# A change to a kernel

A Trainium2 kernel in Tile for eight cores. Each change is traced through the code before it is run; then its result is given, and at the end why.

## The inputs

From the reference program:

~~~python
kernel_name = 'mk_audio_tower_d1_tok_audfeat256_r4_5776eb'
~~~

The reference program's inputs, by name, type and shape, before any split over the cores:

~~~text
x: bfloat16 [8, 750, 64]
L0_tok_w_real: bfloat16 [64, 64, 16]
L0_tok_w_imag: bfloat16 [64, 64, 16]
L0_tok_phases: bfloat16 [16]
L0_attn_W_ih_0: bfloat16 [256, 64]
L0_attn_W_hh_0: bfloat16 [256, 256]
L0_attn_b_ih_0: bfloat16 [256]
L0_attn_b_hh_0: bfloat16 [256]
L0_attn_W_ih_1: bfloat16 [256, 256]
L0_attn_W_hh_1: bfloat16 [256, 256]
L0_attn_b_ih_1: bfloat16 [256]
L0_attn_b_hh_1: bfloat16 [256]
L0_attn_fc_w: bfloat16 [64, 256]
L0_attn_fc_b: bfloat16 [64]
L0_ffn_w1s: bfloat16 [255, 64]
L0_ffn_b1s: bfloat16 [255]
L0_ffn_w2s: bfloat16 [255, 64, 64]
L0_ffn_b2s: bfloat16 [255, 64]
~~~

## The kernel

This version passes the check below.

~~~python
import itertools
import concourse.bass as bass
import concourse.tile as tile
from concourse import mybir
from concourse.masks import make_identity
F32, BF, F16, I32 = mybir.dt.float32, mybir.dt.bfloat16, mybir.dt.float16, mybir.dt.int32
A = mybir.AluOpType
AF = mybir.ActivationFunctionType
AX = mybir.AxisListType
ET = mybir.EngineType
L, C, CP = 12, 62, 63
WARM = 14
TOL = 2.0 ** -9
NT = 6
PIECES = ((0, 2), (2, 4), (4, 5), (5, 6))
def input_shard_spec():
    return {"x": (("core_a", "core_b", "hbm"), None, None)}
def kernel(tc, ins, outs):
    nc = tc.nc
    out = outs[0]
    g = lambda n: ins["L0_" + n][tuple(slice(None) for _ in ins["L0_" + n].shape)]
    x = ins["x"][:, :, :]
    mm = nc.tensor.matmul
    with tc.sbuf_pool(name="const", bufs=1) as cp:
        T = lambda shape, dt, name: cp.tile(shape, dt, name=name)
        idb = T([128, 128], BF, "idb")
        idh = T([128, 128], F16, "idh")
        I2 = T([128, 64], F16, "I2")
        warm = T([128, 512], BF, "warm")
        xx = T([128, 832], BF, "xx")
        xe = T([128, 384], BF, "xe")
        xT = T([128, NT, 132], BF, "xT")
        ph = T([128, 16], BF, "ph")
        off = T([128, 1], F32, "off")
        w2 = T([128, 64, 16], BF, "w2")
        w2r = T([128, 16, 64], BF, "w2r")
        wT = T([128, 8, 128], F16, "wT")
        Wst = T([128, 3, 2, 256], BF, "Wst")
        WT = T([128, 3, 2, 256], BF, "WT")
        U0s = T([128, 2, 64], BF, "U0s")
        U0 = T([66, 256], BF, "U0")
        b1 = T([128, 256], BF, "b1")
        fcs = T([64, 256], BF, "fcs")
        fcT = T([128, 2, 64], BF, "fcT")
        fcb = T([128, 64], BF, "fcb")
        w1s = T([128, 2, 64], BF, "w1s")
        w1T = T([128, 256], BF, "w1T")
        fb1 = T([128, 2], BF, "fb1")
        pb1 = T([128, 2], F32, "pb1")
        nb1 = T([128, 1], F32, "nb1")
        fb2 = T([128, 2, 64], BF, "fb2")
        W2 = [T([128, 8 << e, 64], BF, f"W2_{e}") for e in range(4)]
        W2t = T([128, 8, 64], BF, "W2t")
        ones = T([128, 128], BF, "ones")
        onec = T([128, 1], BF, "onec")
        eps = T([128, 1], F32, "eps")
        Pm = T([128, 256], BF, "Pm")
        Jm = T([128, 127], BF, "Jm")
        Iq = T([128, 2, 256], BF, "Iq")
        Sel = T([128, 2, 23], BF, "Sel")
        cur = [T([128, 2, 64], F16, f"cur{i}") for i in range(2)]
        cur2 = [T([128, 2, 64], F16, f"curb{i}") for i in range(2)]
        h = T([128, NT, 64], F32, "h")
        h2 = T([128, NT, 64], F32, "h2")
        zT = T([66, NT, 128], F16, "zT")
        zT2 = T([66, NT, 128], F16, "zT2")
        H0 = T([128, L, 2, CP], F16, "H0")
        H1 = T([128, 2, NT, 128], F16, "H1")
        Esv = T([128, 2, 2, C], F16, "Esv")
        res = T([128, NT, 64], BF, "res")
        ev = [T([128, 8, (b - a) * 64], BF, f"ev{a}") for a, b in PIECES]
        flag = T([1, 1], I32, "flag")
        mv = T([128, NT, 2], F32, "mv")
        rs = T([128, NT], F32, "rs")
        nm = T([128, NT], F32, "nm")
        z2 = T([128, NT, 64], F32, "z2")
        zz = T([128, NT, 128], F16, "zz")
        zzT = T([128, NT, 128], F16, "zzT")
        ccT = T([128, NT, 128], BF, "ccT")
        ab = T([128, NT, 256], F32, "ab")
        gl = T([128, NT, 256], F32, "gl")
        zd = T([128, NT, 128], F16, "zd")
        PmR = T([128, 9, 128], BF, "PmR")
        GG = T([128, NT, 23], F32, "GG")
        GT = T([128, NT, 2, 128], BF, "GT")
        Ak = [T([128, 9, 128], F16, f"Ak{i}") for i in range(2)]
        Y = [T([128, 23, 64], BF, f"Y{i}") for i in range(2)]
        YU = [T([128, 8, 64], BF, f"YU{i}") for i in range(2)]
        nc.vector.memset(warm[:], 0.0)
        nc.vector.memset(off[0:64], 0.25)
        nc.vector.memset(off[64:128], 0.5)
        nc.vector.memset(xe[:], 0.0)
        nc.vector.memset(xT[:, :, 62:64], 0.0)
        nc.vector.memset(xT[:, :, 126:132], 0.0)
        nc.vector.memset(b1[:], 0.0)
        nc.vector.memset(fcb[:], 0.0)
        nc.vector.memset(fb1[:], 0.0)
        nc.vector.memset(w1s[:, 1, :], 0.0)
        nc.vector.memset(fb2[:, 1, :], 0.0)
        make_identity(nc, idb[:])
        xd = lambda o, dims: bass.AP(tensor=x.tensor, offset=o, ap=dims)
        row = lambda n: g(n).unsqueeze(0)
        load = nc.sync.dma_start
        load(out=ph[:], in_=g("tok_phases").partition_broadcast(128))
        load(out=w2[0:64], in_=g("tok_w_real"))
        load(out=w2[64:128], in_=g("tok_w_imag"))
        for b in range(2):
            load(out=xx[62 * b:62 * b + 62, :], in_=xd(64 * b, [[768, 62], [1, 832]]))
        for b in range(2):
            w = 384 - 64 * b
            load(out=xe[b:b + 1, 0:w], in_=xd((744 + b) * 64, [[w, 1], [1, w]]))
        load(out=U0s[:], in_=g("attn_W_ih_0").rearrange("(m p) k -> p m k", p=128))
        for i, n in enumerate(("W_hh_0", "W_ih_1", "W_hh_1")):
            load(out=Wst[:, i], in_=g("attn_" + n).rearrange("(m p) k -> p m k", p=128))
        load(out=U0[64:65, :], in_=row("attn_b_ih_0"))
        load(out=U0[65:66, :], in_=row("attn_b_hh_0"))
        load(out=b1[0:1, :], in_=row("attn_b_ih_1"))
        load(out=b1[1:2, :], in_=row("attn_b_hh_1"))
        load(out=fcs[:], in_=g("attn_fc_w")[:, :])
        load(out=fcb[0:1, :], in_=row("attn_fc_b"))
        load(out=w1s[:, 0], in_=g("ffn_w1s")[0:128, :])
        load(out=w1s[0:127, 1], in_=g("ffn_w1s")[128:255, :])
        load(out=fb1[:, 0:1], in_=g("ffn_b1s")[0:128].unsqueeze(1))
        load(out=fb1[0:127, 1:2], in_=g("ffn_b1s")[128:255].unsqueeze(1))
        w2s = g("ffn_w2s")
        for hh in range(2):
            pt = slice(64 * hh, 64 * hh + 64)
            for q, a, n in ((0, 0, 1), (1, 1 + hh, 1), (2, 3 + 2 * hh, 2), (4, 7 + 4 * hh, 4)):
                load(out=W2t[pt, q:q + n], in_=w2s[a:a + n].rearrange("f d o -> d f o"))
        load(out=fb2[:, 0], in_=g("ffn_b2s")[0:128, :])
        load(out=fb2[0:127, 1], in_=g("ffn_b2s")[128:255, :])
        for e in range(4):
            n = 2 ** e
            base = 16 * n - 1
            for hh in range(2):
                v = w2s[base + hh * 8 * n:base + (hh + 1) * 8 * n].rearrange("f d o -> d f o")
                load(out=W2[e][hh * 64:hh * 64 + 64], in_=v)
        def constants():
            nc.gpsimd.memset(zT[64:66, :, :], 1.0)
            nc.gpsimd.memset(eps[:], 1e-5)
            nc.gpsimd.memset(ones[:], 1.0)
            nc.gpsimd.memset(H0[:, L - 1, :, 0:1], 0.0)
            nc.gpsimd.memset(H1[:].rearrange("p k i (b c) -> p (k i b) c", b=2)[:, :, 62:64], 0.0)
            nc.gpsimd.memset(onec[:], 1.0)
        def path_constants():
            nc.gpsimd.memset(Iq[:], 0.0)
            for q in range(2):
                nc.gpsimd.tensor_copy(Iq[:, q, 128 * q:128 * q + 128], idb[:])
            nc.gpsimd.memset(Pm[:, 0:1], 0.0)
            nc.gpsimd.memset(Pm[:, 255:256], -1.0)
            nc.gpsimd.tensor_tensor(Jm[:], idb[:, 0:127], idb[:, 127:128].to_broadcast([128, 127]), A.subtract)
            for lv in range(7):
                n = 2 ** lv
                ch = Pm[:, 2 * n - 1:4 * n - 1].rearrange("p (n s) -> p n s", s=2)
                par = Pm[:, n - 1:2 * n - 1]
                nc.gpsimd.tensor_tensor(ch[:, :, 0], par, idb[:, n - 1:2 * n - 1], A.subtract)
                nc.gpsimd.tensor_tensor(ch[:, :, 1], par, Jm[:, n - 1:2 * n - 1], A.add)
            for hh in range(2):
                half = slice(64 * hh, 64 * hh + 64)
                nc.gpsimd.tensor_copy(PmR[:, 0:8, half], Pm[:, 15 + 8 * hh:23 + 8 * hh].unsqueeze(2).to_broadcast([128, 8, 64]))
                nc.gpsimd.tensor_copy(PmR[:, 8:9, half], Pm[:, 1 + hh:2 + hh].unsqueeze(2).to_broadcast([128, 1, 64]))
        def newton_rstd(r, var, pool, w):
            v = pool.tile([128, w], F32, name="nv", tag=f"nw{w}", bufs=3)
            a = pool.tile([128, w], F32, name="na", tag=f"nb{w}", bufs=3)
            yield nc.vector.tensor_scalar(v[:], var, 1e-5, 0.5, A.add, A.mult)
            yield nc.vector.tensor_scalar(r.bitcast(I32), v[:].bitcast(I32), -0.5, 1593272584.0, A.mult, A.add)
            for c in (1.50087896, 1.50000057):
                yield nc.vector.tensor_tensor(a[:], r, r, A.mult)
                yield nc.vector.tensor_tensor(a[:], a[:], v[:], A.mult)
                yield nc.vector.scalar_tensor_tensor(r, a[:], c, r, A.subtract, A.mult)
        with tc.psum_pool(name="pre", bufs=2, reuse_waits="tile") as pre, tc.sbuf_pool(name="sp", bufs=1) as sp:
            ptile = lambda shape, dt, name: pre.tile(shape, dt, name=name, tag="pre", bufs=2)
            slot = lambda j: (j + 1) % NT
            p1 = tc.psum_pool(name="p1", bufs=1, reuse_waits="tile")
            pp = p1.__enter__()
            with tc.manual_schedule(engines={ET.PE, ET.Activation, ET.DVE, ET.Pool}):
                ttile = lambda shape, dt, name: pp.tile(shape, dt, name=name, tag="t", bufs=2)
                pw = [pp.tile([128, 4, 64], F32, name="pw", tag="pw", bufs=2) for _ in range(2)]
                phcs = {}
                pwm = ttile([128, 512], F32, "pwm")
                def dummy(n):
                    for _ in range(n):
                        mm(pwm[:], lhsT=warm[:, 0:128], rhs=warm[:], start=True, stop=True)
                dummy(8)
                INV, MAGIC = 0.15915494309189535, 12582912.0
                u = sp.tile([128, 16], F32, name="u")
                kf = sp.tile([128, 16], F32, name="kf")
                cs = sp.tile([128, 16], F32, name="cs")
                chl = sp.tile([128, 2, 16], F16, name="chl")
                Dg = sp.tile([128, 2, 16, 64], F16, name="Dg")
                nc.vector.tensor_copy(idh[:], idb[:])
                nc.vector.tensor_tensor(I2[:], idb[:, 0:64], idb[:, 64:128], A.add)
                nc.vector.tensor_scalar(u[:], ph[:], INV, off[:], A.mult, A.add)
                nc.vector.tensor_scalar(kf[:], u[:], MAGIC, MAGIC, A.add, A.subtract)
                nc.vector.tensor_sub(u[:], u[:], kf[:])
                nc.scalar.activation(cs[:], u[:], AF.Sin, scale=6.2831850)
                nc.scalar.preload_act_table(AF.Sqrt)
                for q in range(2):
                    nc.scalar.copy(w2r[:, 8 * q:8 * q + 8], w2[:, :, 8 * q:8 * q + 8].rearrange("p c k -> p k c"))
                def diag(eng, hl, q):
                    k = slice(8 * q, 8 * q + 8)
                    eng.tensor_tensor(Dg[:, hl, k], I2[:].unsqueeze(1).to_broadcast([128, 8, 64]),
                                      chl[:, hl, k].unsqueeze(2).to_broadcast([128, 8, 64]), A.mult)
                px = ttile([128, NT, 128], BF, "px")
                for r in range(NT):
                    nc.tensor.transpose(px[:, r, 0:124], xx[0:124, 128 * r:128 * r + 128], idb[0:124, 0:124])
                pe = ptile([128, 3, 128], BF, "pe")
                for r in range(3):
                    nc.tensor.transpose(pe[:, r], xe[:, 128 * r:128 * r + 128], idb[:])
                def xput(copy, r0, r1):
                    copy(xT[:, r0:r1, 0:128].rearrange("p r (b c) -> p r b c", b=2)[:, :, :, 0:62],
                         px[:, r0:r1, 0:124].rearrange("p r (b c) -> p r b c", b=2))
                nc.vector.tensor_copy(chl[:, 0], cs[:])
                nc.vector.tensor_sub(chl[:, 1], cs[:], chl[:, 0])
                diag(nc.gpsimd, 1, 1)
                diag(nc.vector, 0, 0)
                diag(nc.vector, 1, 0)
                diag(nc.vector, 0, 1)
                xput(nc.scalar.copy, 0, 3)
                xput(nc.vector.tensor_copy, 3, 6)
                nc.vector.tensor_copy(xT[:, 0:3, 0:128].rearrange("p r (b c) -> p r b c", b=2)[:, :, :, 62:63],
                                      pe[:, :, 0:2].unsqueeze(3))
                constants()
                def wtrans(i, copy):
                    pwt = ttile([128, 2, 256], BF, "pwt")
                    for k in range(2):
                        for m in range(2):
                            nc.tensor.transpose(pwt[:, k, m * 128:m * 128 + 128], Wst[:, i, m, k * 128:k * 128 + 128], idb[:])
                    copy(WT[:, i], pwt[:])
                for q in range(2):
                    for t in range(2):
                        for m in range(4):
                            k = 8 * q + 2 * m + t
                            for hl in range(2):
                                mm(pw[q][64 * t:64 * t + 64, m], lhsT=w2r[:, k], rhs=Dg[:, hl, k],
                                   start=(m == 0 and hl == 0), stop=(hl == 1), skip_group_check=True)
                    ms = slice(4 * q, 4 * q + 4)
                    nc.scalar.copy(wT[:, ms, 0:64], pw[q][:])
                    nc.vector.tensor_sub(wT[:, ms, 64:128], pw[q][:], wT[:, ms, 0:64])
                pu = ptile([64, 256], BF, "pu")
                for m in range(2):
                    nc.tensor.transpose(pu[:, m * 128:m * 128 + 128], U0s[:, m], idb[:])
                nc.scalar.copy(U0[0:64, :], pu[:])
                wtrans(0, nc.scalar.copy)
                wtrans(1, nc.vector.tensor_copy)
                mv1 = sp.tile([128, NT, 2], F32, name="mv1")
                rs1 = sp.tile([128, NT], F32, name="rs1")
                st1 = sp.tile([128, NT, 6], F32, name="st1")
                xc = sp.tile([128, NT, 64], F32, name="xc")
                z1 = sp.tile([128, NT, 64], F16, name="z1")
                groups = ((0, 1), (1, 2), (2, 3), (3, 4), (4, 6))
                def conv(j, halves=(0, 1)):
                    v = slot(j)
                    a, b = next(x for x in groups if x[0] <= v < x[1])
                    if a not in phcs:
                        pool, tag = (pre, "pre") if a == 4 else (pp, "pw" if a == 1 else "phc")
                        phcs[a] = pool.tile([128, b - a, 64], F32, name="phc", tag=tag, bufs=2)
                    for m in range(4 * halves[0], 4 * halves[-1] + 4):
                        d, r = divmod(j + m, 6)
                        for hl in range(2):
                            mm(phcs[a][:, v - a], lhsT=xT[:, r, d:d + 128], rhs=wT[:, m, 64 * hl:64 * hl + 64],
                               start=(m == 0 and hl == 0 and v == a), stop=(m == 7 and hl == 1), skip_group_check=True)
                def bn(a, b):
                    for v in range(a, b):
                        yield nc.vector.bn_stats(out=st1[:, v], in_=phcs[a][:, v - a])
                    for v in range(a, b):
                        yield nc.vector.bn_aggr(out=mv1[:, v], in_=st1[:, v])
                def center(a, b):
                    yield nc.vector.tensor_tensor(xc[:, a:b], phcs[a][:], mv1[:, a:b, 0:1].to_broadcast([128, b - a, 64]), A.subtract)
                def scale(a, b):
                    yield nc.vector.tensor_tensor(z1[:, a:b], xc[:, a:b], rs1[:, a:b].unsqueeze(2).to_broadcast([128, b - a, 64]), A.mult)
                def keep(a, b):
                    nc.vector.tensor_copy(h[:, a:b], phcs[a][:])
                def zput(a, b):
                    pz = ptile([64, 3, 128], F16, "pz")
                    for v in range(a, b):
                        nc.tensor.transpose(pz[:, v - a], z1[:, v], idh[:])
                    nc.vector.tensor_copy(zT[0:64, a:b, :], pz[:, 0:b - a])
                def newton(mvj, r, eng):
                    v = sp.tile([128, 1], F32, name="nv", tag="nv1", bufs=3)
                    a = sp.tile([128, 1], F32, name="na", tag="na1", bufs=3)
                    yield eng.tensor_scalar(v[:], mvj[:, 1:2], 1e-5, 0.5, A.add, A.mult)
                    yield eng.tensor_scalar(r.bitcast(I32), v[:].bitcast(I32), -0.5, 1593272584.0, A.mult, A.add)
                    for c in (1.50087896, 1.50000057):
                        yield eng.tensor_scalar(a[:], v[:], r, r, A.mult, A.mult)
                        yield eng.tensor_scalar(r, a[:], c, r, A.subtract, A.mult)
                def run(*gens):
                    gens = list(gens)
                    while gens:
                        gens = [x for x in gens if next(x, None) is not None]
                conv(5)
                wtrans(2, nc.scalar.copy)
                run(bn(0, 1))
                nc.scalar.activation(rs1[:, 0:1], mv1[:, 0, 1:2], AF.Sqrt, bias=eps[:])
                nc.scalar.preload_act_table(AF.Gelu)
                run(center(0, 1))
                conv(0)
                b1s = bn(1, 2)
                next(b1s)
                keep(0, 1)
                next(b1s)
                nc.vector.reciprocal(rs1[:, 0:1], rs1[:, 0:1])
                n1 = newton_rstd(rs1[:, 1:2], mv1[:, 1, 1:2], sp, 1)
                next(n1)
                run(scale(0, 1))
                conv(1)
                run(itertools.islice(n1, 3), bn(2, 3))
                run(newton(mv1[:, 2], rs1[:, 2:3], nc.gpsimd))
                path_constants()
                conv(2)
                zput(0, 1)
                n3 = itertools.chain(bn(3, 4), newton_rstd(rs1[:, 3:4], mv1[:, 3, 1:2], sp, 1))
                run(n1, itertools.chain(center(1, 2), itertools.islice(n3, 2), center(2, 3)))
                run(scale(1, 2))
                keep(1, 2)
                run(itertools.islice(n3, 2))
                conv(3)
            def late_weights():
                pf = ptile([128, 2, 64], BF, "pf")
                for k in range(2):
                    nc.tensor.transpose(pf[:, k], fcs[:, k * 128:k * 128 + 128], idb[0:64, 0:64])
                nc.vector.tensor_copy(fcT[:], pf[:])
                p1 = ptile([64, 256], BF, "p1t")
                for m in range(2):
                    nc.tensor.transpose(p1[:, m * 128:m * 128 + 128], w1s[:, m], idb[:])
                nc.vector.tensor_copy(w1T[0:64, :], p1[:])
                nc.vector.tensor_copy(w1T[64:128, :], p1[:])
                nc.vector.memset(nb1[:], -3.0e38)
                nc.vector.tensor_copy(pb1[:], fb1[:])
                nc.vector.tensor_scalar(nb1[0:127], fb1[0:127, 0:1], -1.0, None, A.mult)
                for q in range(2):
                    for b, a, w in ((1, 1, 1), (2, 3, 2), (4, 7, 4)):
                        nc.vector.tensor_tensor(Sel[:, q, b:b + w], Iq[:, q, a:a + w], Iq[:, q, a + w:a + 2 * w], A.add)
                    nc.vector.tensor_copy(Sel[:, q, 0:1], Iq[:, q, 0:1])
                    for e in range(4):
                        w = 2 ** e
                        with nc.allow_low_precision("sums of zeros and a one"):
                            nc.vector.tensor_reduce(Sel[:, q, 7 + w:7 + 2 * w], Iq[:, q, 16 * w - 1:32 * w - 1].rearrange("p (m q) -> p q m", q=w),
                                                    AX.X, A.add)
            def zv(l):
                return zT[:, slot(l // 2), 64 * (l % 2):64 * (l % 2) + C]
            def h1(l, k=slice(None)):
                if l < 0:
                    return H1[:, k, NT - 1, 63:63 + C]
                return H1[:, k, l // 2, 64 * (l % 2):64 * (l % 2) + C]
            def h0(l, k):
                return H0[:, l, k, 1:1 + C] if l >= 0 else H0[:, L - 1, k, 0:C]
            class Steps:
                def __init__(self, pool):
                    self.pool, self.p0, self.p1 = pool, {}, {}
                def u0(self, i, l, last=False):
                    ps = self.p0[i] = self.pool.tile([128, 2, C], F32, name="ps0", tag="t", bufs=2)
                    for m in range(2):
                        mm(ps[:, m], lhsT=U0[:, m * 128:m * 128 + 128], rhs=zv(l), start=(m == 0), stop=(last and m == 1), skip_group_check=True)
                def hh0(self, i, l):
                    for k in range(2):
                        for m in range(2):
                            mm(self.p0[i][:, m], lhsT=WT[:, 0, k, m * 128:m * 128 + 128], rhs=h0(l - 1, k), start=False, stop=(k == 1), skip_group_check=True)
                def tanh0(self, i, l):
                    nc.scalar.activation(H0[:, l, :, 1:1 + C], self.p0.pop(i)[:], AF.Tanh)
                def b1(self, i):
                    ps = self.p1[i] = self.pool.tile([128, 2, C], F32, name="ps1", tag="pw", bufs=2)
                    for m in range(2):
                        mm(ps[:, m], lhsT=b1[:, m * 128:m * 128 + 128], rhs=ones[:, 0:C], start=(m == 0), stop=False, skip_group_check=True)
                def ih1(self, i, l, last=False):
                    for k in range(2):
                        for m in range(2):
                            mm(self.p1[i][:, m], lhsT=WT[:, 1, k, m * 128:m * 128 + 128], rhs=h0(l, k), start=False, stop=(last and k == 1), skip_group_check=True)
                def hh1(self, i, l):
                    for k in range(2):
                        for m in range(2):
                            mm(self.p1[i][:, m], lhsT=WT[:, 2, k, m * 128:m * 128 + 128], rhs=h1(l - 1, k), start=False, stop=(k == 1), skip_group_check=True)
                def tanh1(self, i, l):
                    nc.scalar.activation(h1(l), self.p1.pop(i)[:], AF.Tanh)
            def fc(j):
                po = ptile([128, 64], F32, "po")
                for k in range(2):
                    mm(po[:], lhsT=H1[:, k, j], rhs=fcT[:, k], start=(k == 0), stop=False)
                mm(po[:], lhsT=ones[:], rhs=fcb[:], start=False, stop=True)
                yield nc.vector.tensor_add(h2[:, j], h[:, slot(j)], po[:])
                st = sp.tile([128, 6], F32, name="bnst", tag="bnst", bufs=6)
                yield nc.vector.bn_stats(out=st[:], in_=h2[:, j])
                yield nc.vector.bn_aggr(out=mv[:, j], in_=st[:])
            def normal(j):
                for dst in (zz[:, j, 0:64], z2[:, j]):
                    yield nc.vector.tensor_scalar(dst, h2[:, j], mv[:, j, 0:1], rs[:, j:j + 1], A.subtract, A.mult)
                yield low(j) or True
            def fc_pool(j):
                run(fc(j))
                fc_pool_rest(j)
            def touch(pool, weights):
                pw = pool.tile([1, 8], F32, name="touch", tag="phc", bufs=2)
                for w in weights:
                    mm(pw[:], lhsT=onec[:], rhs=w[:, 0:8, 0], start=True, stop=True)
            def fc_pool_rest(j):
                run(newton(mv[:, j], rs[:, j:j + 1], nc.gpsimd))
                shift(j, nc.gpsimd)
            def shift(j, eng):
                eng.tensor_scalar(nm[:, j:j + 1], mv[:, j, 0:1], rs[:, j:j + 1], -1.0, A.mult, A.mult)
            def normal_act(j):
                for dst in (zz[:, j, 0:64], z2[:, j]):
                    nc.scalar.activation(dst, h2[:, j], AF.Identity, bias=nm[:, j:j + 1], scale=rs[:, j:j + 1])
            def low(j):
                nc.vector.tensor_sub(zz[:, j, 64:128], z2[:, j], zz[:, j, 0:64])
            def ztr(j, eng=nc.scalar.copy):
                pz = ptile([128, 128], F16, "pz2")
                nc.tensor.transpose(pz[:], zz[:, j], idh[:])
                eng(zzT[:, j], pz[:])
                for hh in range(2):
                    eng(zd[64 * hh:64 * hh + 64, j], pz[0:64])
            def score(j):
                pS = ptile([128, 2, 128], F32, "pS")
                for q in range(2):
                    mm(pS[:, q], lhsT=w1T[:, 128 * q:128 * q + 128], rhs=zzT[:, j], start=(q == 0), stop=(q == 1), skip_group_check=True)
                nc.vector.tensor_scalar(ccT[:, j], pS[:, 0], nb1[:], None, A.is_gt)
                return pS
            def magnitude(j, pS, q):
                nc.scalar.activation(ab[:, j, 128 * q:128 * q + 128], pS[:, q], AF.Abs, bias=pb1[:, q:q + 1])
            def gelu(j):
                nc.scalar.activation(gl[:, j], ab[:, j], AF.Gelu)
            def scored(j):
                pS = score(j)
                for q in range(2):
                    magnitude(j, pS, q)
                gelu(j)
            def masked(j, a, b, pool, tag="pa"):
                pa = pool.tile([128, 4, 128], F32, name="pa", tag=tag, bufs=2)
                for s in range(a, b):
                    mm(pa[:, s - a], lhsT=PmR[:, s], rhs=ccT[:, j], start=(s == a), stop=(s == b - 1), skip_group_check=True)
                nc.vector.scalar_tensor_tensor(Ak[j % 2][:, a:b], pa[:, 0:b - a], -0.5,
                                               zd[:, j].unsqueeze(1).to_broadcast([128, b - a, 128]), A.is_gt, A.mult)
            def onpath(j):
                pq = ptile([128, 2, 128], F32, "pq")
                for q in range(2):
                    mm(pq[:, q], lhsT=Pm[:, 128 * q:128 * q + 128], rhs=ccT[:, j], start=(q == 0), stop=(q == 1), skip_group_check=True)
                return pq
            def gated(j, pq):
                nc.vector.scalar_tensor_tensor(GT[:, j].rearrange("p q t -> p (q t)"), pq[:].rearrange("p q t -> p (q t)"), -0.5, gl[:, j],
                                               A.is_gt, A.mult)
            def gates(j):
                pgg = ptile([128, 23], F32, "pgg")
                for q in range(2):
                    mm(pgg[:], lhsT=GT[:, j, q], rhs=Sel[:, q], start=(q == 0), stop=(q == 1))
                nc.scalar.copy(GG[:, j], pgg[:])
            def ysum(j, py):
                for q in range(2):
                    mm(py[:, j], lhsT=GT[:, j, q], rhs=fb2[:, q], start=(j == 0 and q == 0), stop=False, skip_group_check=True)
                for src, n in ((YU[j % 2], 4 if j < NT - 1 else 8), (Y[j % 2][:, 15:23], 0 if j < NT - 1 else 8)):
                    for q in range(n):
                        mm(py[:, j], lhsT=idb[:], rhs=src[:, q], start=False, stop=False, skip_group_check=True)
                nc.vector.tensor_add(res[:, j], h2[:, j], py[:, j])
            class Experts:
                def __init__(self, j, pool, fill):
                    self.j, self.pool, self.fill, self.pt = j, pool, fill, None
                def bank(self):
                    return self.pool.tile([128, 8, 64], F32, name="pt", tag="pt", bufs=3)
                def slip(self, k):
                    for fn in self.fill.get(k, ()):
                        fn()
                def gate(self, pt, q0, w):
                    j = self.j
                    nc.vector.tensor_tensor(Y[j % 2][:, q0:q0 + w], pt[:, 0:w], GG[:, j, q0:q0 + w].unsqueeze(2).to_broadcast([128, w, 64]), A.mult)
                def upper(self):
                    Yj, Uj, Aj = Y[self.j % 2], YU[self.j % 2], Ak[self.j % 2]
                    pt = self.bank()
                    mm(pt[:], lhsT=Aj[:, 8], rhs=W2t[:], start=True, stop=True)
                    self.slip(0)
                    top, pt = pt, self.bank()
                    for s in range(8):
                        for e in range(3):
                            n = 1 << e
                            mm(pt[:, n - 1:2 * n - 1], lhsT=Aj[:, s], rhs=W2[e][:, s * n:(s + 1) * n],
                               start=(s == 0 and e == 0), stop=(s == 7), skip_group_check=True)
                        if s % 2:
                            self.slip(1 + s // 2)
                        if s == (1 if self.j else 3):
                            self.gate(top, 0, 8)
                    self.gate(pt, 8, 7)
                    nc.gpsimd.tensor_tensor(Uj[:, 0:7], Yj[:, 0:7], Yj[:, 8:15], A.add)
                    nc.gpsimd.tensor_copy(Uj[:, 7:8], Yj[:, 7:8])
                def leaves(self, a, b):
                    Yj, Uj, Aj = Y[self.j % 2], YU[self.j % 2], Ak[self.j % 2]
                    if self.pt is None:
                        self.pt = self.bank()
                    for s in range(a, b):
                        mm(self.pt[:], lhsT=Aj[:, s], rhs=W2[3][:, s * 8:(s + 1) * 8], start=(s == 0), stop=(s == 7), skip_group_check=True)
                        if s < 7:
                            self.slip(5 + s)
                    if b == 8:
                        self.gate(self.pt, 15, 8)
                        if self.j < NT - 1:
                            nc.gpsimd.tensor_tensor(Uj[:], Uj[:], Yj[:, 15:23], A.add)
                            nc.gpsimd.tensor_tensor(Uj[:, 0:4], Uj[:, 0:4], Uj[:, 4:8], A.add)
                        self.slip(12)
            with tc.manual_schedule(engines={ET.PE, ET.Activation, ET.DVE, ET.Pool}):
                n = L + WARM
                ls = [(-WARM + i) % L for i in range(n)]
                st = Steps(pp)
                st.u0(0, ls[0], last=True)
                for i in range(n + 1):
                    if i < n:
                        l = ls[i]
                        if i > 0:
                            st.hh0(i, l)
                        st.tanh0(i, l)
                        if l == L - 1 and WARM - L <= i < n - 1:
                            nc.vector.tensor_copy(Esv[:, 0], H0[:, L - 1, :, 1:1 + C])
                    if i > 0:
                        l = ls[i - 1]
                        st.ih1(i - 1, l, last=(i == 1))
                        if i == WARM + 3:
                            run(fc(0))
                            run(newton(mv[:, 0], rs[:, 0:1], nc.vector))
                            run(normal(0))
                        if i > 1:
                            st.hh1(i - 1, l)
                        st.tanh1(i - 1, l)
                        if l == L - 1 and WARM - L <= i - 1 < n - 1:
                            nc.vector.tensor_copy(Esv[:, 1], h1(L - 1))
                    if i == 0:
                        conv(4)
                        zput(1, 2)
                        n4 = itertools.chain(bn(4, 6), newton_rstd(rs1[:, 4:6], mv1[:, 4:6, 1], sp, 2))
                        run(itertools.islice(n3, 3), itertools.islice(n4, 2))
                        run(scale(2, 3))
                        run(n3, itertools.islice(n4, 2), center(3, 4))
                        run(itertools.islice(n4, 1))
                    if i == 2:
                        zput(2, 3)
                        run(scale(3, 4))
                        run(itertools.islice(n4, 3), center(4, 6))
                        keep(2, 3)
                    if i == 4:
                        zput(3, 4)
                        run(n4)
                        run(scale(4, 6))
                        keep(3, 4)
                        keep(4, 6)
                    if i == 6:
                        zput(4, 6)
                    if i + 1 < n:
                        st.u0(i + 1, ls[i + 1])
                    if i < n:
                        st.b1(i)
                    if i == 8:
                        late_weights()
                    k = i - (WARM + 3)
                    if k == 2:
                        run(fc(1))
                        n1 = newton_rstd(rs[:, 1:2], mv[:, 1, 1:2], sp, 1)
                    if k == 5:
                        ztr(0, nc.vector.tensor_copy)
                        run(itertools.islice(n1, 3))
                    if k == 6:
                        pS = score(0)
                        run(itertools.islice(n1, 3))
                        f2 = fc(2)
                        run(itertools.islice(f2, 1))
                    if k == 7:
                        magnitude(0, pS, 0)
                        masked(0, 8, 9, pp, "phc")
                        run(n1, f2)
                        fc_pool_rest(2)
                        masked(0, 0, 4, pp, "phc")
                        shift(1, nc.vector)
                    if k == 8:
                        magnitude(0, pS, 1)
                        gelu(0)
                        masked(0, 4, 8, pp, "phc")
                    if i in (10, 15):
                        touch(pp, (W2t,) if i == 10 else W2[0:2])
                pq = onpath(0)
                gated(0, pq)
                normal_act(1)
                low(1)
                D = sp.tile([128, 2, 2, C], F32, name="D")
                dm = sp.tile([128, 1], F32, name="dm")
                di = sp.tile([128, 1], BF, name="di")
                ends = (H0[:, L - 1, :, 1:1 + C], h1(L - 1))
                nc.vector.tensor_sub(D[:, 0], ends[0], Esv[:, 0])
                nc.vector.tensor_sub(D[:, 1], ends[1], Esv[:, 1])
                def spread():
                    nc.vector.tensor_reduce(dm[:], D[:].rearrange("p a b c -> p (a b c)"), AX.X, A.max, apply_absolute_value=True)
                    nc.vector.tensor_scalar(di[:], dm[:], TOL, None, A.is_gt)
                def verdict():
                    pd = ptile([1, 1], F32, "pd")
                    mm(pd[:], lhsT=di[:], rhs=onec[:], start=True, stop=True)
                    nc.vector.tensor_copy(flag[:], pd[:])
                p1.__exit__(None, None, None)
                with tc.psum_pool(name="p4", bufs=1, reuse_waits="tile") as pp:
                    py = pp.tile([128, NT, 64], F32, name="py")
                    def filling(j):
                        f = {k: [] for k in range(13)}
                        add = lambda k, fn, *args: f[k].append(lambda: fn(*args))
                        if j + 1 < NT:
                            add(1, scored, j + 1)
                            add(3, masked, j + 1, 8, 9, pp)
                            add(3, masked, j + 1, 0, 4, pp)
                            f[4].append(lambda: gated(j + 1, onpath(j + 1)))
                            add(6, masked, j + 1, 4, 8, pp)
                            add(8, gates, j + 1)
                        if j + 2 < NT:
                            add(7, normal_act, j + 2)
                            add(8, low, j + 2)
                            add(11, ztr, j + 2)
                        if j + 3 < NT:
                            add(9, fc_pool, j + 3)
                        if j > 0:
                            add(10, ysum, j - 1, py)
                        return f
                    def first(again=False):
                        f = {k: [] for k in range(13)}
                        add = lambda k, fn, *args: f[k].append(lambda: fn(*args))
                        add(2, gates, 0)
                        add(2, ztr, 1)
                        add(3, scored, 1)
                        if not again:
                            add(4, spread)
                        add(5, masked, 1, 8, 9, pp)
                        add(5, masked, 1, 0, 4, pp)
                        f[6].append(lambda: gated(1, onpath(1)))
                        add(7, normal_act, 2)
                        if not again:
                            add(7, verdict)
                        add(8, low, 2)
                        add(11, fc_pool, 3)
                        add(11, masked, 1, 4, 8, pp)
                        add(12, gates, 1)
                        add(12, ztr, 2)
                        t = Experts(0, pp, f)
                        t.upper()
                        return t
                    t0 = first()
                    t0.leaves(0, 6)
                    bad = nc.values_load(flag[:], min_val=0, max_val=128)
                    with tc.If(bad > 0):
                        nc.vector.tensor_copy(cur[0][:, :, 1:63], H0[:, L - 1, :, 0:C])
                        nc.vector.tensor_copy(cur[1][:, :, 1:63], h1(-1))
                        nc.vector.tensor_copy(zT2[:, 0:5], zT[:, 1:6])
                        nc.vector.tensor_copy(zT2[:, 5:6], zT[:, 0:1])
                        with tc.For_i(0, C, 1):
                            with tc.For_i(0, L, 1) as l:
                                ps = [ptile([128, 2, C], F32, f"ps{i}") for i in range(2)]
                                zl = zT2[:].rearrange("p i t -> p (i t)")[:, bass.ds(l * 64, C)]
                                for i in range(2):
                                    for m in range(2):
                                        mw = slice(m * 128, m * 128 + 128)
                                        if i == 0:
                                            mm(ps[0][:, m], lhsT=U0[:, mw], rhs=zl, start=(m == 0), stop=False, skip_group_check=True)
                                        else:
                                            mm(ps[1][:, m], lhsT=b1[:, mw], rhs=ones[:, 0:C], start=(m == 0), stop=False, skip_group_check=True)
                                        for w, r in (((0, 0),), ((1, 0), (2, 1)))[i]:
                                            for k in range(2):
                                                mm(ps[i][:, m], lhsT=WT[:, w, k, mw], rhs=cur[r][:, k, 1:63], start=False,
                                                   stop=(k == 1 and w != 1), skip_group_check=True)
                                    nc.scalar.activation(cur[i][:, :, 1:63], ps[i][:], AF.Tanh)
                                nc.vector.tensor_copy(H1[:].rearrange("p k i t -> p k (i t)")[:, :, bass.ds(l * 64, C)], cur[1][:, :, 1:63])
                            for i in range(2):
                                nc.vector.tensor_copy(cur2[i][:, :, 1:62], cur[i][:, :, 1:62])
                                nc.vector.tensor_copy(cur[i][:, :, 2:63], cur2[i][:, :, 1:62])
                                nc.vector.memset(cur[i][:, :, 1:2], 0.0)
                        for j in range(2):
                            run(fc(j))
                            run(newton(mv[:, j], rs[:, j:j + 1], nc.vector))
                            run(normal(j))
                        ztr(0)
                        fc_pool(2)
                        scored(0)
                        masked(0, 8, 9, pp)
                        masked(0, 0, 4, pp)
                        masked(0, 4, 8, pp)
                        gated(0, onpath(0))
                        first(True)
                        t0.leaves(0, 6)
                    t0.leaves(6, 8)
                    for j in range(1, NT):
                        t = Experts(j, pp, filling(j))
                        t.upper()
                        t.leaves(0, 8)
                    ysum(NT - 1, py)
            with tc.collective(replica_groups=[list(range(8))], shared_outs=[e[:] for e in ev], sems=len(PIECES)) as c:
                for i, (a, b) in enumerate(PIECES):
                    inc = c.remote_dma_broadcast_einops(ev[i][:], res[:, a:b].rearrange("p j o -> p (j o)"), remote_sem=c.sems[i],
                                                        repeat="R p f -> S p R f")
                    c.wait_inc(c.sems[i], inc, acquire=[ev[i][:]])
            for i, (a, b) in enumerate(PIECES):
                for j in range(a, b):
                    for bb in range(2):
                        w = C if 2 * j + bb < 3 else C - 1
                        dst = bass.AP(tensor=out[:, :, :].tensor, offset=(2 * j + bb) * 64, ap=[[768, w], [735 * 64, 8], [1, 64]])
                        eng = nc.scalar if i == len(PIECES) - 1 and bb else nc.sync
                        eng.dma_start(out=dst, in_=ev[i][64 * bb:64 * bb + w, :, 64 * (j - a):64 * (j - a) + 64])
~~~

## The check

Each version is built for the chip and then run in the instruction-level simulator with its race detector on. The run must end, and the outputs must be finite and agree with the reference within bounds. A version can fail by a data race, a semaphore race, a deadlock, NaN or inf, wrong values, a read of memory that it has not written, or a refusal by the build. The simulator fills memory that was never written with NaN and refuses most reads of bytes that still belong to an earlier tile. Tile gives a tile its slot at its first write; tiles of one tag take their slots in the order in which the code first writes them, while other ready work may be reordered; a deadlock over slots is found when the kernel is built.

## Change 1, to the kernel above

~~~diff
--- before.py
+++ after.py
@@ -201,15 +201,12 @@
                     k = slice(8 * q, 8 * q + 8)
                     eng.tensor_tensor(Dg[:, hl, k], I2[:].unsqueeze(1).to_broadcast([128, 8, 64]),
                                       chl[:, hl, k].unsqueeze(2).to_broadcast([128, 8, 64]), A.mult)
-                px = ttile([128, NT, 128], BF, "px")
+                px = [ttile([128, 3, 128], BF, "px") for _ in range(2)]
                 for r in range(NT):
-                    nc.tensor.transpose(px[:, r, 0:124], xx[0:124, 128 * r:128 * r + 128], idb[0:124, 0:124])
-                pe = ptile([128, 3, 128], BF, "pe")
-                for r in range(3):
-                    nc.tensor.transpose(pe[:, r], xe[:, 128 * r:128 * r + 128], idb[:])
+                    nc.tensor.transpose(px[r // 3][:, r % 3, 0:124], xx[0:124, 128 * r:128 * r + 128], idb[0:124, 0:124])
                 def xput(copy, r0, r1):
                     copy(xT[:, r0:r1, 0:128].rearrange("p r (b c) -> p r b c", b=2)[:, :, :, 0:62],
-                         px[:, r0:r1, 0:124].rearrange("p r (b c) -> p r b c", b=2))
+                         px[r0 // 3][:, :, 0:124].rearrange("p r (b c) -> p r b c", b=2))
                 nc.vector.tensor_copy(chl[:, 0], cs[:])
                 nc.vector.tensor_sub(chl[:, 1], cs[:], chl[:, 0])
                 diag(nc.gpsimd, 1, 1)
@@ -218,8 +215,6 @@
                 diag(nc.vector, 0, 1)
                 xput(nc.scalar.copy, 0, 3)
                 xput(nc.vector.tensor_copy, 3, 6)
-                nc.vector.tensor_copy(xT[:, 0:3, 0:128].rearrange("p r (b c) -> p r b c", b=2)[:, :, :, 62:63],
-                                      pe[:, :, 0:2].unsqueeze(3))
                 constants()
                 def wtrans(i, copy):
                     pwt = ttile([128, 2, 256], BF, "pwt")
@@ -234,6 +229,12 @@
                             for hl in range(2):
                                 mm(pw[q][64 * t:64 * t + 64, m], lhsT=w2r[:, k], rhs=Dg[:, hl, k],
                                    start=(m == 0 and hl == 0), stop=(hl == 1), skip_group_check=True)
+                    if q == 0:
+                        pe = ptile([128, 3, 128], BF, "pe")
+                        for r in range(3):
+                            nc.tensor.transpose(pe[:, r], xe[:, 128 * r:128 * r + 128], idb[:])
+                        nc.vector.tensor_copy(xT[:, 0:3, 0:128].rearrange("p r (b c) -> p r b c", b=2)[:, :, :, 62:63],
+                                              pe[:, :, 0:2].unsqueeze(3))
                     ms = slice(4 * q, 4 * q + 4)
                     nc.scalar.copy(wT[:, ms, 0:64], pw[q][:])
                     nc.vector.tensor_sub(wT[:, ms, 64:128], pw[q][:], wT[:, ms, 0:64])
@@ -248,18 +249,16 @@
                 st1 = sp.tile([128, NT, 6], F32, name="st1")
                 xc = sp.tile([128, NT, 64], F32, name="xc")
                 z1 = sp.tile([128, NT, 64], F16, name="z1")
-                groups = ((0, 1), (1, 2), (2, 3), (3, 4), (4, 6))
-                def conv(j, halves=(0, 1)):
+                def conv(j, p0=0, p1=16):
                     v = slot(j)
-                    a, b = next(x for x in groups if x[0] <= v < x[1])
-                    if a not in phcs:
-                        pool, tag = (pre, "pre") if a == 4 else (pp, "pw" if a == 1 else "phc")
-                        phcs[a] = pool.tile([128, b - a, 64], F32, name="phc", tag=tag, bufs=2)
-                    for m in range(4 * halves[0], 4 * halves[-1] + 4):
+                    if v not in phcs:
+                        pool, tag = (pre, "pre") if v == 4 else (pp, "pw" if v == 1 else "phc")
+                        phcs[v] = pool.tile([128, 1, 64], F32, name="phc", tag=tag, bufs=2)
+                    for p in range(p0, p1):
+                        hl, m = divmod(p, 8)
                         d, r = divmod(j + m, 6)
-                        for hl in range(2):
-                            mm(phcs[a][:, v - a], lhsT=xT[:, r, d:d + 128], rhs=wT[:, m, 64 * hl:64 * hl + 64],
-                               start=(m == 0 and hl == 0 and v == a), stop=(m == 7 and hl == 1), skip_group_check=True)
+                        mm(phcs[v][:, 0], lhsT=xT[:, r, d:d + 128], rhs=wT[:, m, 64 * hl:64 * hl + 64],
+                           start=(p == 0), stop=(p == 15), skip_group_check=True)
                 def bn(a, b):
                     for v in range(a, b):
                         yield nc.vector.bn_stats(out=st1[:, v], in_=phcs[a][:, v - a])
@@ -482,6 +481,16 @@
                     Yj, Uj, Aj = Y[self.j % 2], YU[self.j % 2], Ak[self.j % 2]
                     if self.pt is None:
                         self.pt = self.bank()
+                    if self.j == NT - 1:
+                        for e0, e1 in ((0, 6), (6, 8)):
+                            pt = self.pt if e0 == 0 else self.bank()
+                            for s in range(8):
+                                mm(pt[:, 0:e1 - e0], lhsT=Aj[:, s], rhs=W2[3][:, s * 8 + e0:s * 8 + e1], start=(s == 0), stop=(s == 7),
+                                   skip_group_check=True)
+                                if e0 == 0:
+                                    self.slip(5 + s)
+                            self.gate(pt, 15 + e0, e1 - e0)
+                        return
                     for s in range(a, b):
                         mm(self.pt[:], lhsT=Aj[:, s], rhs=W2[3][:, s * 8:(s + 1) * 8], start=(s == 0), stop=(s == 7), skip_group_check=True)
                         if s < 7:
@@ -518,26 +527,34 @@
                         if l == L - 1 and WARM - L <= i - 1 < n - 1:
                             nc.vector.tensor_copy(Esv[:, 1], h1(L - 1))
                     if i == 0:
-                        conv(4)
                         zput(1, 2)
-                        n4 = itertools.chain(bn(4, 6), newton_rstd(rs1[:, 4:6], mv1[:, 4:6, 1], sp, 2))
-                        run(itertools.islice(n3, 3), itertools.islice(n4, 2))
+                        n4 = itertools.chain(bn(4, 5), newton_rstd(rs1[:, 4:5], mv1[:, 4, 1:2], sp, 1))
+                        run(itertools.islice(n3, 3), itertools.islice(n4, 3))
                         run(scale(2, 3))
-                        run(n3, itertools.islice(n4, 2), center(3, 4))
-                        run(itertools.islice(n4, 1))
+                        keep(2, 3)
+                        run(n3, itertools.islice(n4, 3), center(3, 4))
+                    if i == 1:
+                        conv(4, 0, 6)
                     if i == 2:
                         zput(2, 3)
-                        run(scale(3, 4))
-                        run(itertools.islice(n4, 3), center(4, 6))
-                        keep(2, 3)
+                        conv(4, 6, 12)
+                        run(scale(3, 4), n4, center(4, 5))
+                        run(scale(4, 5))
+                        n5 = itertools.chain(bn(5, 6), newton_rstd(rs1[:, 5:6], mv1[:, 5, 1:2], sp, 1))
+                    if i == 3:
+                        conv(4, 12, 16)
                     if i == 4:
                         zput(3, 4)
-                        run(n4)
-                        run(scale(4, 6))
+                        run(itertools.islice(n5, 6), center(5, 6))
                         keep(3, 4)
-                        keep(4, 6)
                     if i == 6:
-                        zput(4, 6)
+                        zput(4, 5)
+                        run(n5)
+                        run(scale(5, 6))
+                        keep(4, 5)
+                        keep(5, 6)
+                    if i == 8:
+                        zput(5, 6)
                     if i + 1 < n:
                         st.u0(i + 1, ls[i + 1])
                     if i < n:
~~~

### Trace

1. Hunks in order.
 - `px` becomes two tiles `[128, 3, 128]` BF, tag "t" (bufs 2). The `pe` block leaves this place, and `xput` indexes `px[r0 // 3]`.
 - The copy of `pe` into `xT[..., 62:63]` leaves its old place.
 - The `pe` transposes (tag "pre") and that copy reappear inside the `q == 0` trip, after the `pw[0]` matmuls.
 - `conv` is rewritten with positions p 0..15, a tile per slot `phcs[v]` of `[128, 1, 64]`, and no `groups`.
 - `leaves` has a branch for j = 5 with two banks, tag "pt".
 - The i = 0..8 schedule changes: `conv(4)` is split in three, `n4` covers slot 4 only, and a new `n5` covers slot 5. These use `mv1`, `rs1`, `xc`, `z1`, `zT` and tags nw1/nb1.

2. Tag "t". The first-write order is `pwm`, `px[0]`, `px[1]`, then `pwt`. With two slots, `px[1]` needs `pwm` released. The only use of `pwm` is `dummy(8)`, earlier on the PE, so it is free by then. `pwt` needs `px[0]` or `px[1]` released; `xput(nc.scalar.copy, 0, 3)` reads `px[0]`. On ACT that copy precedes `nc.scalar.copy(wT...)`, and its inputs are PE transposes issued before. `px[r // 3][:, r % 3]` for r = 0, 2, 3, 5 gives (0,0), (0,2), (1,0), (1,2), and `xput(…, 3, 6)` reads `px[1][:, :, 0:124]`, shape `[128,3,2,62]` against `xT[:, 3:6]`. Shapes match.

3. Does the moved `pe` stall a cycle? PE waits for `Dg[:, :, 0:8]`, made by `diag(nc.vector, 0, 0)` and `(1, 0)`, both earlier on DVE. DVE then waits for `pe`, and only afterwards does the `wT` subtract of `pw[0]`. The first `conv` comes after the whole loop, so column 62 of `xT` is in place before its reads. The copy touches columns 62 and 126, the xputs 0:62 and 64:126. No overlap.

4. `conv`. For p = 0, (hl, m) = (0, 0) with start. For p = 7, (0, 7). For p = 8, (1, 0). For p = 15, (1, 7) with stop. All 16 terms occur once in one bank with one `start`. Every tile holds one group, so no second start clears its written bits, which the Trainium skill's PSUM page says happens over the whole bank and quadrant. The split 0–6, 6–12, 12–16 covers all 16, and matmuls issued between go to other tiles. The parameter `p1` shadows the pool only inside `conv`.

5. Tag "phc" (2 slots): v = 0, 2, 3, 5 in write order. v = 3 follows `keep(0, 1)`. v = 5 is first written at i = 1 by `conv(4, 0, 6)` and needs v = 2 released. Its last reader is `keep(2, 3)`, moved to i = 0. DVE before that keep waits only on PE work issued earlier (`zput(1, 2)`, `conv(3)`). No cycle. Later `touch` at i = 10 comes after `keep(3, 4)` and `keep(5, 6)`.

6. Tag "pre". `phcs[4]` holds one slot from `conv(3)` to `keep(4, 5)` at i = 6. The `pz` tiles of i = 0, 2, 4, 6 use the other slot, each released by its own copy. That closes. Tags nw1/nb1 (3 bufs) are now first written by n1, n3, n4, n5 and, at k == 5, a second n1; n5 needs a free slot, and the first n1's tile is finished before the recurrence.

7. Deadlines of `zT`. `ls[i] = (10 + i) % 12`, so slots are read as i = 0,1: 0; 8,9: 4; 10,11: 5. `u0(8)` is issued at i = 7, after `zput(4, 5)` at i = 6. `u0(10)` is issued at i = 9, after `zput(5, 6)` at i = 8. In time.

8. Generators, slot 4. `n4` has 2 bn steps and 8 Newton steps. At i = 0, 3 + 3 steps are taken, so bn is finished. At i = 2, `run(scale(3, 4), n4, center(4, 5))` takes the last four; `center(4, 5)` in the first round reads `mv1[:, 4]`, written at i = 0. `n3`: 4 steps before the recurrence, 3 then 3 at i = 0, total 10; `center(3, 4)` there follows `bn(3, 4)`. Good.

9. Generators, slot 5. `n5 = itertools.chain(bn(5, 6), ...)` is created at i = 2 but starts only at i = 4: `run(itertools.islice(n5, 6), center(5, 6))`. `run` takes one step of each generator per round: `gens = [x for x in gens if next(x, None) is not None]`.
 - Round 1, first generator: `bn_stats(out=st1[:, 5], ...)`.
 - Round 1, second generator: `center(5, 6)`, that is `xc[:, 5:6] = phcs[5] - mv1[:, 5:6, 0:1]`.
 - Round 2, first generator: `bn_aggr(out=mv1[:, 5], ...)`.

 Is `mv1[:, 5]` written earlier by something else? The printed `bn` calls cover (0,1), (1,2), (2,3), (3,4), (4,5), (5,6); `mv1` has no memset and no other writer. In the old code `bn(4, 6)` was exhausted at i = 0 before `center(4, 6)` at i = 2. The new code lacks that lead.

 Both instructions are on DVE under `manual_schedule`, so the centre goes ahead of the aggregate. Tile orders the later write behind the read; it cannot supply the mean. So this is no race.

10. What does the read give? `mv1` has its slot since `bn(0, 1)`. It comes from `sp`, opened at the start beside the still open `const` pool, so no earlier tile owned these bytes. They were never written, and the simulator holds NaN there. `xc[:, 5]` becomes NaN in every element. At i = 6 `run(n5)` and `scale(5, 6)` make `z1[:, 5]` NaN; at i = 8 `zput(5, 6)` puts it in `zT[0:64, 5]`; `u0(10)` multiplies it and tanh carries it through the recurrence. The outputs would be NaN.

11. `leaves` for j = 5. Trips e0 = 0: `pt[:, 0:6]`, weights `s*8 : s*8+6`, slips 5..12. e0 = 6: a new bank, `pt[:, 0:2]`, gate to `Y[1][:, 21:23]`. Widths 6 and 2 cover 15:23. The second bank is the fourth "pt" tile of this j, and `top` was gated earlier. `slip(10)` runs `ysum(4)` as before; the last `ysum(5)` reads `Y[1][:, 15:23]` after both gates. Clean.

12. Weighing: steps 2–8 and 11 close. Step 9 is certain on every schedule: the mean of slot 5 is used one round before it exists. The cause is a read of unwritten bytes. Since such memory is filled with NaN and the refusal concerns bytes of an earlier tile, the first visible failure should be NaN on the way, with an outright complaint about the unwritten read as the second possibility.

Verdict before the run: it produces NaN or inf (chance of passing: 3 in 100).

### Result

The version read memory that it had not written, or went out of bounds.

~~~text
concourse.bass_interp.WorkerFailure: Worker process crashed during simulation: 1 (exit code 1), 2 (exit code 1), 3 (exit code 1), 4 (exit code 1), 5 (exit code 1), 6 (exit code 1), 7 (exit code 1), 8 (exit code 1)
Worker 1 raised RuntimeError: Attempt to read data for sbuf tensor mv1_340 (id: 85) accessed memory that's uninitialized
(The other workers' errors are in this exception's `raised`, and on stderr.)
~~~

## Trying a fix

Steps 9 and 10 found this fault. The uninitialized sbuf tensor `mv1_340` is `mv1`, whose `mv1[:, 5:6, 0:1]` `center(5, 6)` reads in round 1 at `i == 4`, before the round 2 `bn_aggr`. The repair must finish both `bn(5, 6)` steps first.

~~~diff
--- before.py
+++ after.py
@@ -546,5 +546,6 @@
                     if i == 4:
                         zput(3, 4)
-                        run(itertools.islice(n5, 6), center(5, 6))
+                        run(itertools.islice(n5, 2))
+                        run(itertools.islice(n5, 4), center(5, 6))
                         keep(3, 4)
                     if i == 6:
~~~

The first two steps of `n5` write `st1[:, 5]` and `mv1[:, 5]`; only then does the centre read the mean. Still six of ten steps run at `i == 4` and four at `i == 6`, so `rs1[:, 5:6]` is finished before `scale(5, 6)`, and `zput(5, 6)` still precedes `u0(10)`. No tile is added. The remaining risk is a slot or value fault in the other hunks that the early stop hid; their recount closes. Chance of passing: 90 in 100.

The patched version passed the check.

The pass confirms that two steps of `n5` ahead of `center(5, 6)` are enough and that nothing else in the version fails the check; no hunk was tested alone, and the patched version was not run on a chip. The patch cures the fault. It gives up only the interleaving of the centre with the two `bn(5, 6)` steps: the centre now runs beside the first of the other four. The counts of six and four steps hold.

## Why change 1 failed

The deciding rule comes from how the code issues work: under `manual_schedule`, DVE keeps the order in which `run` steps its generators, and Tile orders a consumer issued ahead of its producer as read before write. The passing kernel was protected because `n4` gave both `bn_stats` and both `bn_aggr` steps of `bn(4, 6)` at i = 0, ahead of `center(4, 6)` at i = 2.

A chip would be harmed too (not run): the centre would subtract leftover bytes, and the mean arriving later is never used for `xc[:, 5]`.

The trace in hindsight. Step 9 decided it: right instruction pair, right column, right rounds. The cause was right, but the kind of failure put first was not what the run reported.

Step 10, "The outputs would be NaN", is false: the simulator stopped at the read, so no output appeared. Step 12, "the refusal concerns bytes of an earlier tile" and "the first visible failure should be NaN on the way", is false: the read of `mv1`, never written there, was itself refused as uninitialised, which that step ranked second.

The patched version keeps everything else, so the check accepts the `px`, `pe`, `conv` and last-`leaves` changes of steps 2 to 8 and 11 together. Step 5, "waits only on PE work issued earlier", is too narrow: before that keep, `scale(2, 3)` on DVE also waits for `rs1[:, 2:3]`, which the `nc.gpsimd` `newton` writes. That work is issued earlier too, so the step's conclusion stands.

To carry over. When a statistics generator is split and interleaved round by round with its consumer, count the steps until the producing one and check that it is issued before the consumer's step that reads its result; such a read on DVE, placed ahead of the only writer of its bytes, is refused here as uninitialised, not left to show up later as NaN.
